# A change to a kernel

A Trainium2 kernel in raw Bass. Each change is traced through the code before it is run; then its result is given, and at the end why.

## The reference

~~~python
import numpy as np
import jax
import jax.numpy as jnp
def _softmax(x, axis=-1):
    return jax.nn.softmax(x, axis=axis)
def _gelu(x):
    return jax.nn.gelu(x, approximate=True)
def _silu(x):
    return jax.nn.silu(x)
def _sigmoid(x):
    return jax.nn.sigmoid(x)
def _layernorm(x, axis=-1, eps=1e-5):
    m = jnp.mean(x, axis=axis, keepdims=True)
    v = jnp.var(x, axis=axis, keepdims=True)
    return (x - m) / jnp.sqrt(v + eps)
def _scatter_add(tgt, idx, src, axis=0):
    return tgt.at[idx].add(src)
def _segment_sum(src, seg, n):
    return jax.ops.segment_sum(src, seg, n)
kernel_name = 'mk_adj_preln_d1_adj_256_5315cd'
def setup_inputs(seed: int = 0):
    np.random.seed(seed)
    _w = jnp.asarray
    def _rec_inputs():
        import jax
        import jax.numpy as jnp
        _gk = jax.random.key(seed)
        x = -0.0005207 + 1.001 * jax.random.normal(jax.random.fold_in(_gk, 1), (8192, 256), jnp.float32)
        _a = jax.random.bernoulli(jax.random.fold_in(_gk, 2), 0.00390625, (8192, 8192))
        adj = _a.astype(jnp.int32)
        return x, adj
    x, adj = _rec_inputs()
    def _L0_gnn_setup():
        import jax, jax.numpy as jnp
        import numpy as np
        N, F_IN, F_OUT = (8192, 256, 256)
        ALPHA = 0.2
        NEG = -9000000000000000.0
        key = jax.random.key(seed)
        k1, k2, k3, k4, k5 = jax.random.split(key, 5)
        h = jax.random.normal(k1, (N, F_IN), dtype=jnp.float32)
        adj = jax.random.randint(k2, (N, N), 0, 2, dtype=jnp.int32)
        W_w = jax.random.normal(k3, (F_IN, F_OUT), dtype=jnp.float32) / np.sqrt(F_IN)
        W_b = jax.random.normal(k4, (F_OUT,), dtype=jnp.float32) * 0.01
        a = jax.random.normal(k5, (2 * F_OUT, 1), dtype=jnp.float32) / np.sqrt(2 * F_OUT)
        return {'h': h, 'adj': adj, 'W_w': W_w, 'W_b': W_b, 'a': a}
    _L0_gnn_all = _L0_gnn_setup()
    _L0_gnn_in = {k: v for k, v in _L0_gnn_all.items() if k in ('W_w', 'W_b', 'a', )}
    del _L0_gnn_all
    return {
        "x": x,
        "adj": adj,
        "L0_gnn_W_w": _L0_gnn_in["W_w"],
        "L0_gnn_W_b": _L0_gnn_in["W_b"],
        "L0_gnn_a": _L0_gnn_in["a"],
    }
def reference(x, adj, L0_gnn_W_w, L0_gnn_W_b, L0_gnn_a):
    import jax
    import jax.numpy as jnp
    def _L0_gnn_ref(h, adj, W_w, W_b, a):
        import jax, jax.numpy as jnp
        import numpy as np
        N, F_IN, F_OUT = (8192, 256, 256)
        ALPHA = 0.2
        NEG = -9000000000000000.0
        Wh = h @ W_w + W_b
        a1 = a[:F_OUT, 0]
        a2 = a[F_OUT:, 0]
        e = jax.nn.leaky_relu((Wh @ a1)[:, None] + (Wh @ a2)[None, :], negative_slope=ALPHA)
        attention = jnp.where(adj > 0, e, NEG)
        attention = jax.nn.softmax(attention, axis=1)
        h_prime = attention @ Wh
        return h_prime
    h = jnp.maximum(_layernorm(x, axis=-1), 0.0)
    x = x + _L0_gnn_ref(h, adj, L0_gnn_W_w, L0_gnn_W_b, L0_gnn_a)
    return x
_drawn_inputs = setup_inputs
def setup_inputs(seed=0):
    import zlib
    import numpy as np
    out = dict(_drawn_inputs(seed))
    spreads = {}
    factors = {'L0_gnn_W_b': 6.633}
    for name, (base, spread) in spreads.items():
        noise = np.random.default_rng([zlib.crc32(name.encode()), seed]).standard_normal(out[name].shape)
        drawn = base * np.exp(spread * noise) if base else spread * noise
        out[name] = jnp.asarray(drawn.astype(out[name].dtype))
    for name, factor in factors.items():
        out[name] = (out[name] * factor).astype(out[name].dtype)
    return out
~~~

## The kernel

This version passes the check below. Parts that the changes do not touch are left out, as marked.

~~~python
import concourse.bass as bass
from concourse import mybir
from contextlib import ExitStack
from math import log
F32 = mybir.dt.float32
F16 = mybir.dt.float16
BF16 = mybir.dt.bfloat16
I32 = mybir.dt.int32
U8 = mybir.dt.uint8
ALU = mybir.AluOpType
ACT = mybir.ActivationFunctionType
AX = mybir.AxisListType
P = 128
QP = 32
NQ = P // QP
SLOPE = 0.2
GAIN = (1.0 - SLOPE) / SLOPE
EPS = 1e-5
EXPONENT = 0x7F800000
HEADROOM = 2.0 ** 11
TOP_WEIGHT = 2.0 ** -2
SCALE = 2.0 ** 14
TINY = 2.0 ** -100
RSQRT_SEED = float(0x5F3759DF)
ROOT_ABOVE = float(0x1FC00000)
def gat_layer(nc, x, adj, W_w, W_b, a, out):
    N, F = x.shape
    F1 = F + 1
    F2 = F + 2
    NB = N // P
    R = 1024
    NS = N // R
    M = R // P
    H = M // 2
    NC = 4
    Y = NB // NC
    CW = Y // 4
    NI = Y // 2
    NK = NB // 2
    SETS = 8
    SQ = R // QP // SETS
    NSET = NC * SETS
    R8 = 12
    RING = 4
    KF = F // P
    PAIRS = NB // 2
    WH = 6
    GROUPS = [(0, 0, 1, 0), (0, 1, 2, 4)] + [(b // Y, b % Y // 4, b % Y // 4 + 2, b) for b in range(8, NB, 8)]
    STATS_AT = [None, None, (0, 2), (2, 2)] + [(4 * g - 12, 4) for g in range(4, 9)]
    STEPS = 12
    XG = Y
    x_cols = x.rearrange("(a k w c e) f -> a k c w (e f)", a=NQ, k=NC, w=CW, c=QP)
    x_rows = x.rearrange("(s h m p) f -> s h p m f", h=2, m=H, p=P)
    out_rows = out.rearrange("(s h m p) f -> s h p m f", h=2, m=H, p=P)
    adj_v = adj.rearrange("(s n q r) (a k j) -> s n k a r q j", n=SETS, q=SQ, r=QP, a=NQ, k=NC)
    q_dram = nc.dram_tensor("q_rows", [NS, R], F32)
    q_store = q_dram.ap().rearrange("s r -> (s r)").rearrange("(a z c e) -> a c z e", a=NQ, z=NC * CW, c=QP)
    ctx = ExitStack()
    with ctx:
        def sb(name, shape, dt):
            return ctx.enter_context(nc.sbuf_tensor(name, shape, dt))
        def sem(name):
            return ctx.enter_context(nc.semaphore(name))
        X = sb("X", [P, NB, F2], F32)
        X16 = X[:, :, :].bitcast(F16).rearrange("p b (k f) -> p b k f", k=2)
        rows8 = sb("adj_rows8", [P, R8, SQ, 4 * QP * CW], U8)
        cols8 = sb("adj_cols8", [P, 2, CW, R, 4], U8)
        xr = sb("xr", [P, 2, H, F], F32)
        none = sb("rows_without_edge", [P, M], F32)
        part_mean = sb("part_mean", [P, F], F32)
        r_j = sb("r_j", [P, NB], F32)
        r_2 = r_j[:, :].rearrange("p (k e) -> p k e", e=2)
        c_j = sb("c_j", [P, NB], F32)
        sigma = sb("sigma", [P, NB // 2], F32)
        rden = sb("rden", [P, M], F32)
        EB = 2 * RING
        work = sb("work", [P, 2 * RING * R + EB * R + R], F32)
        Wt = work[:, 0:2 * RING * R].rearrange("p (u e i) -> p u e i", u=RING, e=2)
        Et = work[:, 2 * RING * R:(2 * RING + EB) * R].bitcast(F16).rearrange("p (b k i) -> p b k i", b=EB, k=2)
        q_odd = sb("q_odd", [P, R], F32)
        q_bc = [work[:, (2 * RING + EB) * R:], q_odd[:, :]]
        x_in = work[:, 0:NB * F].rearrange("p (b f) -> p b f", b=NB)
        scratch = xr[:, :, :, :].rearrange("p k m f -> p (k m f)")
        hT = cols8[:, 1].rearrange("p w i e -> p (w i e)").bitcast(F32)[:, 0:4 * F].rearrange("p (k c n) -> p k c n", k=2, c=KF)
        hs = scratch[:, 0:KF * PAIRS].rearrange("p (c n) -> p c n", c=KF)
        ones = scratch[:, 512:640]
        a_row = scratch[:, 640:1152].rearrange("p (n f) -> p n f", n=2)
        hb = scratch[:, 640:896]
        prod = scratch[:, 1152:1408]
        st = scratch[:, 1408:1504].rearrange("p (n v) -> p n v", n=XG)
        mv = scratch[:, 1504:1536].rearrange("p (n v) -> p n v", n=XG)
# ... lines 92 to 95 left out
        s_t = scratch[:, 1824:1952].rearrange("p (b n) -> p b n", n=2)
# ... lines 97 to 99 left out
        mean = sb("mean_hw", [P, F], F32)
        Wx = q_odd[:, 0:KF * F2].rearrange("p (k f) -> p k f", k=KF)
        bias = q_odd[:, KF * F2:(KF + 1) * F2]
        ident = q_odd[:, (KF + 1) * F2:(KF + 1) * F2 + P]
        t_j = sb("t_j", [P, NB], F32)
        z_j = sb("z_j", [P, NB], F32)
        q_j = sb("q_j", [P, NB], F32)
# ... lines 107 to 109 left out
        GROUP = [max(g for g in range(len(GROUPS)) if GROUPS[g][3] <= b) for b in range(NB)]
        acc = ctx.enter_context(nc.psum_tensor("acc", [P, M, 512], F32))
        ps_hT = [acc[:, 0, :], acc[:, 1, :]]
        ps_wh = acc[:, 2:2 + WH, :]
        ps_sum = acc[:, 7, 0:1]
        ps_top = acc[:, 0, :]
        ps_mean = acc[:, 1, :]
        s_par = sem("params_loaded")
        s_bias = sem("bias_loaded")
        s_x = [sem(f"x_loaded{k}") for k in range(len(GROUPS))]
        s_rows = [sem(f"adj_loaded{k}") for k in range(R8)]
        s_q0 = sem("first_q_stored")
        s_qst = sem("q_stored")
        s_q = sem("q_loaded")
        s_xr = [sem(f"x_rows_loaded{k}") for k in range(2)]
        s_xb = [sem(f"x_rows_and_bias{k}") for k in range(2)]
        s_out = [sem(f"out_stored{k}") for k in range(2)]
# ... lines 127 to 141 left out
        s_whp = sem("wh_in_psum")
        s_st = sem("s_t_read")
# ... lines 144 to 148 left out
        s_X = sem("X_ready")
# ... lines 150 to 152 left out
        s_dg = sem("extremes_on_diagonal")
        s_top = sem("extremes_of_all_ready")
        s_zt = sem("exponents_ready")
        s_exp = sem("exps_ready")
        s_qn = sem("q_ready")
        s_rf = sem("r_and_sigma_ready")
        s_hb = sem("mean_h_ready")
        s_tot = sem("mean_wh_in_psum")
        s_mean = sem("mean_wh_ready")
        s_T = sem("adj_transposed")
        s_W = sem("products_ready")
        s_M = sem("weights_ready")
        s_H = sem("weights_hi_ready")
        s_E = sem("weights_split")
        s_pe = sem("units_multiplied")
        s_fin = sem("acc_complete")
        s_rden = sem("rden_ready")
        s_ev = sem("acc_read")
        s_pm = sem("mean_part_ready")
        s_mn = sem("means_added")
        NPE = NK - 3
        block = ctx.enter_context(nc.Block())
        @block.sync
        def _(sp):
            def load_x(g):
                k, lo, hi, b = GROUPS[g]
                xk = x_in[:, k * Y:(k + 1) * Y, :].rearrange("p (w e) f -> p w (e f)", e=4)
                for q in range(NQ):
                    sp.dma_start(xk[QP * q:QP * (q + 1), lo:hi], x_cols[q, k][:, lo:hi]).then_inc(s_x[g], 16)
            load_x(0)
            for k in range(KF):
                sp.dma_start(Wx[:, k, 0:F], W_w[k * P:(k + 1) * P, :]).then_inc(s_par, 16)
            for k in range(2):
                sp.dma_start(a_row[:, k, :], a[k * F:(k + 1) * F, :].rearrange("f o -> o f").broadcast_to([P, F])).then_inc(s_par, 16)
            for g in range(1, len(GROUPS)):
                load_x(g)
            sp.dma_start(bias[:, 0:F], W_b.rearrange("(o f) -> o f", o=1).broadcast_to([P, F])).then_inc(s_bias, 16)
            def load_q(s):
                sp.dma_start(q_bc[s % 2], q_dram.ap()[s:s + 1, :].broadcast_to([P, R])).then_inc(s_q, 16)
            def load_xr(s, half):
                sp.dma_start(xr[:, half], x_rows[s, half]).then_inc(s_xr[half], 16)
            def store(s, half):
                sp.dma_start(out_rows[s, half], xr[:, half]).then_inc(s_out[half], 16)
            def store_q(q, lo, hi, done):
                sp.dma_start(q_store[q][:, lo:hi], q_j[QP * q:QP * (q + 1), 4 * lo:4 * hi].rearrange("p (z e) -> p z e", e=4)).then_inc(done, 16)
            NZ = NC * CW
            sp.wait_ge(s_qn, 1)
            store_q(0, 0, NZ // 2, s_q0)
            sp.wait_ge(s_q0, 16)
            load_q(0)
            store_q(0, NZ // 2, NZ, s_qst)
            for q in range(1, NQ):
                store_q(q, 0, NZ, s_qst)
            sp.wait_ge(s_qst, 16 * NQ)
            sp.wait_ge(s_X, NB)
            sp.wait_ge(s_mean, 1)
            for s in range(NS):
                if s + 1 < NS:
                    sp.wait_ge(s_W, NK * s + 1)
                    load_q(s + 1)
                if s:
                    for half in range(2):
                        sp.wait_ge(s_mn, M * s - H * (1 - half))
                        store(s - 1, half)
                for half in range(2):
                    if s:
                        sp.wait_ge(s_out[half], 16 * s)
                    load_xr(s, half)
            for half in range(2):
                sp.wait_ge(s_mn, M * NS - H * (1 - half))
                store(NS - 1, half)
            for half in range(2):
                sp.wait_ge(s_out[half], 16 * NS)
        @block.gpsimd
        def _(pool):
            nc.gpsimd.memset(ident, 0.0).then_inc(s_ident, 1)
            pool.wait_ge(s_ident, 1)
            nc.gpsimd.affine_select(out=ident, in_=ident, compare_op=ALU.not_equal, fill=1.0, base=0,
                                    pattern=[[-1, P]], channel_multiplier=1).then_inc(s_ident, 1)
            def normalise(b):
                pool.wait_ge(s_norm, GROUP[b] + 1)
                nc.gpsimd.tensor_scalar(x_in[:, b, :], x_in[:, b, :], rstd[:, b:b + 1], shift[:, b:b + 1],
                                        ALU.mult, ALU.add).then_inc(s_hp, 1)
            def load_quadrant(n, q):
                s, k, m = n // NSET, n % NSET // SETS, n % SETS
                pool.dma_start(rows8[QP * q:QP * (q + 1), n % R8], adj_v[s, m, k, q]).then_inc(s_rows[n % R8], 16)
            def load_adj(n):
                if n >= R8:
                    pool.wait_ge(s_T, n - R8 + 1)
                for q in range(NQ):
                    load_quadrant(n, q)
            def add_mean(s):
                pool.wait_ge(s_mean, 1)
                for m in range(M):
                    pool.wait_ge(s_ev, M * s + m + 1)
                    if M * s + m:
                        pool.wait_ge(s_mn, M * s + m)
                    nc.gpsimd.tensor_scalar(part_mean[:, :], mean[:, :], none[:, m:m + 1], None, ALU.mult).then_inc(s_pm, 1)
                    pool.wait_ge(s_pm, M * s + m + 1)
                    nc.gpsimd.tensor_tensor(xr[:, m // H, m % H, :], xr[:, m // H, m % H, :], part_mean[:, :], ALU.add).then_inc(s_mn, 1)
            def add_bias(s, half):
                pool.wait_ge(s_xr[half], 16 * s + 16)
                pool.dma_start(xr[:, half], W_b.rearrange("(o m f) -> o m f", o=1, m=1).broadcast_to([P, H, F]),
                               accum_op=ALU.add).then_inc(s_xb[half], 16)
            for b in range(4, NB):
                normalise(b)
                turn, at = divmod(b - 4, 3)
                if at < 2 and 2 * turn + at < NQ * SETS:
                    load_quadrant(*divmod(2 * turn + at, NQ))
            pool.wait_ge(s_q, 16)
            for n in range(SETS, NSET * NS):
                load_adj(n)
                if n >= NSET and n % NSET == R8 + 9:
                    add_mean(n // NSET - 1)
                if n % NSET == 2 * R8 + 3:
                    for half in range(2):
                        add_bias(n // NSET, half)
        @block.scalar
        def _(act):
            act.wait_ge(s_ones, 1)
            nc.scalar.activation(sc[:, 20:21], ones[:, 0:1], ACT.Exp)
            act.wait_ge(s_par, 16 * (KF + 2))
            nc.scalar.activation(prod, Wx[:, 0, 0:F], ACT.Square, accum_out=sc[:, 0:1])
            nc.scalar.activation(X[:, NB - 3, 0:F], Wx[:, 1, 0:F], ACT.Square, accum_out=sc[:, 1:2]).then_inc(s_wsq, 1)
            def normalise(b):
                act.wait_ge(s_norm, GROUP[b] + 1)
                nc.scalar.activation(x_in[:, b, :], x_in[:, b, :], ACT.Relu, scale=rstd[:, b:b + 1],
                                     bias=shift[:, b:b + 1]).then_inc(s_h, 1)
            def copy_hT(p):
                act.wait_ge(s_ht, 2 * p + 2)
                if p >= 2:
                    act.wait_ge(s_whp, 2 * p - 2)
                for c in range(KF):
                    nc.scalar.activation(hT[:, p % 2, c, :], ps_hT[p % 2][:, 2 * c * P:2 * c * P + 2 * P], ACT.Relu,
                                         accum_out=hs[:, c, p:p + 1]).then_inc(s_hT, 1)
            def column_exps(p):
                act.wait_ge(s_tt, p + 1)
                nc.scalar.activation(c_j[:, 2 * p:2 * p + 2], s_t[:, 2 * p:2 * p + 2, 1], ACT.Exp, scale=-1.0,
                                     bias=t_top[:, p:p + 1]).then_inc(s_cexp, 1)
            def x_high(b):
                act.wait_ge(s_cexp, b // 2 + 1)
                nc.scalar.mul(X16[:, b, 0, 0:F], ps_wh[:, b % WH, 0:F], c_j[:, b:b + 1]).then_inc(s_xhi, 1)
            for b in range(4):
                normalise(b)
            copy_hT(0)
            for p in range(PAIRS + 1):
                if p >= 2:
                    x_high(2 * p - 4)
                    x_high(2 * p - 3)
                if p >= 1:
                    column_exps(p - 1)
                if p + 1 < PAIRS:
                    copy_hT(p + 1)
            def product(g, i):
                s, k = g // NC, NI * (g % NC) + i
                if k == 0:
                    act.wait_ge(s_q, 16 * s + 16)
                before = NK * s + k - RING
                if before >= 0:
                    act.wait_ge(s_E, before + 1)
                for e in range(2):
                    ins = nc.scalar.mul(Wt[:, i % RING, e, :], q_bc[s % 2], r_j[:, 2 * k + e:2 * k + e + 1])
                ins.then_inc(s_W, 1)
            def high(g, i):
                s, k = g // NC, NI * (g % NC) + i
                act.wait_ge(s_M, NK * s + k + 1)
                before = NK * s + k - RING
                if before >= 0:
                    row, u = before // NK, before % NK
                    if u >= NK - 2:
                        act.wait_ge(s_fin, M * row + M)
                    else:
                        act.wait_ge(s_pe, NPE * row + max(u, 1))
                at = 2 * (i % RING)
                nc.scalar.mul(Et[:, at:at + 2, 0, :], Wt[:, i % RING], SCALE).then_inc(s_H, 1)
            act.wait_ge(s_zt, 1)
            nc.scalar.activation(q_j[:, :], z_j[:, :], ACT.Exp, scale=-GAIN)
            nc.scalar.activation(sc[:, 9:10], sc[:, 5:6], ACT.Exp, scale=GAIN).then_inc(s_exp, 1)
            act.wait_ge(s_zt, 2)
            nc.scalar.activation(r_j[:, :], t_j[:, :], ACT.Exp, scale=-GAIN)
            nc.scalar.activation(t_fac, t_top, ACT.Exp, scale=-1.0, bias=sc[:, 13:14]).then_inc(s_exp, 1)
            x_high(NB - 2)
            x_high(NB - 1)
            act.wait_ge(s_rf, 1)
            def between_rows(g):
                product(g, 5)
                high(g, 2)
            product(0, 0)
            product(0, 1)
            high(0, 0)
            product(0, 2)
            high(0, 1)
            product(0, 3)
            product(0, 4)
            for g in range(NC * NS):
                for i in range(NI):
                    later, at = divmod(NI * g + i + RING, NI)
                    if g == 0 and i == 0:
# ... lines 351 to 364 left out
        def _(dve):
            steps = [0]
            def step(ins):
                steps[0] += 1
                ins.then_inc(s_chain, 1)
                dve.wait_ge(s_chain, steps[0])
            nc.vector.memset(ones, 1.0).then_inc(s_ones, 1)
            def stats(g, lo, hi):
                b = GROUPS[g][3]
                dve.wait_ge(s_x[g], 16 * NQ)
                for n in range(lo, hi):
                    nc.vector.bn_stats(st[:, b % XG + n, :], x_in[:, b + n, :]).then_inc(s_bn, 1)
            def of_group(g):
                k, lo, hi, b = GROUPS[g]
                return b, 4 * (hi - lo)
            def variances(g, lo, hi):
                b, n = of_group(g)
                dve.wait_ge(s_bn, b + hi)
                for i in range(lo, hi):
                    ins = nc.vector.bn_aggr(mv[:, b % XG + i, :], st[:, b % XG + i, :])
                ins.then_inc(s_var, hi - lo)
            def root_step(g, k):
                b, n = of_group(g)
                a, v, y = newt[:, 0:n], var[:, 0:n], rstd[:, b:b + n]
                mean_x, var_x = mv[:, b % XG:b % XG + n, 0], mv[:, b % XG:b % XG + n, 1]
                if k == 0:
                    dve.wait_ge(s_var, b + n)
                    ins = nc.vector.tensor_scalar(v, var_x, EPS, None, ALU.add)
                else:
                    dve.wait_ge(s_root, (STEPS - 1) * g + k)
                    if k == 1:
                        ins = nc.vector.tensor_scalar(y.bitcast(I32), v.bitcast(I32), -0.5, RSQRT_SEED, ALU.mult, ALU.add)
                    elif k == STEPS - 1:
                        nc.vector.scalar_tensor_tensor(out=shift[:, b:b + n], in0=mean_x, scalar=-1.0, in1=y,
                                                       op0=ALU.mult, op1=ALU.mult).then_inc(s_norm, 1)
                        dve.wait_ge(s_norm, g + 1)
                        return
                    elif k % 3 == 2:
                        ins = nc.vector.scalar_tensor_tensor(out=a, in0=y, scalar=-0.5, in1=y, op0=ALU.mult, op1=ALU.mult)
                    elif k % 3 == 0:
                        ins = nc.vector.tensor_tensor(a, a, v, ALU.mult)
                    else:
                        ins = nc.vector.scalar_tensor_tensor(out=y, in0=a, scalar=1.5, in1=y, op0=ALU.add, op1=ALU.mult)
                ins.then_inc(s_root, 1)
            def read_s_t(p):
                dve.wait_ge(s_whp, 2 * p + 2)
                at = 2 * p % WH
                nc.vector.tensor_copy(s_t[:, 2 * p:2 * p + 2, :], ps_wh[:, at:at + 2, F:F2]).then_inc(s_st, 1)
            def greater_t(p):
                dve.wait_ge(s_st, p + 1)
                nc.vector.tensor_scalar(t_top[:, p:p + 1], s_t[:, 2 * p, 1:2], s_t[:, 2 * p + 1, 1:2], sc[:, 12:13],
                                        ALU.min, ALU.add).then_inc(s_tt, 1)
            def x_low(b):
                dve.wait_ge(s_xhi, b + 1)
                nc.vector.scalar_tensor_tensor(out=X16[:, b, 1, 0:F], in0=ps_wh[:, b % WH, 0:F], scalar=c_j[:, b:b + 1],
                                               in1=X16[:, b, 0, 0:F], op0=ALU.mult, op1=ALU.subtract).then_inc(s_X, 1)
            def inverse_power(o, v, top_value):
                step(nc.vector.tensor_scalar(o.bitcast(I32), v.bitcast(I32), EXPONENT, EXPONENT, ALU.bitwise_and, ALU.bitwise_xor))
                step(nc.vector.tensor_scalar(o, o, top_value, None, ALU.mult))
            def norms_at_once(g):
                b, n = of_group(g)
                variances(g, 0, n)
                for k in range(STEPS):
                    root_step(g, k)
# ... lines 429 to 444 left out
            def bounds():
                dve.wait_ge(s_sq, 1)
                nc.vector.tensor_copy(sc[:, 2:3], ps_sum).then_inc(s_sqr, 1)
                dve.wait_ge(s_sqr, 1)
                step(nc.vector.tensor_scalar(sc[:, 3:4].bitcast(I32), sc[:, 2:3].bitcast(I32), 0.5, ROOT_ABOVE, ALU.mult, ALU.add))
                step(nc.vector.tensor_scalar(sc[:, 3:4], sc[:, 3:4], float(F) ** 0.5, 1.0, ALU.mult, ALU.max))
                inverse_power(sc[:, 8:9], sc[:, 3:4], 2.0 * HEADROOM)
                nc.vector.tensor_scalar(sc[:, 12:13], sc[:, 8:9].bitcast(I32), log(2.0) * 2.0 ** -23, -127.0 * log(2.0), ALU.mult, ALU.add).then_inc(s_lnx, 1)
                dve.wait_ge(s_lnx, 1)
            def norms(p, turn):
                for g in range(2, len(GROUPS)):
                    at, turns = STATS_AT[g]
                    each = 8 // turns
                    n = p - at
                    if turn == 0 and 1 <= n < turns + (g > 2):
                        variances(g, each * n - each, each * n)
                    if turn == 1 and 0 <= n < turns:
                        stats(g, each * n, each * n + each // 2)
                    if turn == 2 and 0 <= n < turns:
                        stats(g, each * n + each // 2, each * n + each)
                    if g == 2 and turn == 4 and n == turns - 1:
                        variances(g, each * n, each * n + each)
                        for k in range(STEPS):
                            root_step(g, k)
                    step_now = 5 * (n - turns) + turn
                    if g > 2 and 0 <= step_now < STEPS:
                        root_step(g, step_now)
            def pair(p):
                norms(p, 0)
                if p >= 1:
                    read_s_t(p - 1)
                norms(p, 1)
                if p >= 1:
                    greater_t(p - 1)
                norms(p, 2)
                if p >= 2:
                    x_low(2 * p - 4)
                norms(p, 3)
                if p >= 2:
                    x_low(2 * p - 3)
                norms(p, 4)
            def bias_s_t():
                dve.wait_ge(s_bias, 16)
                for n in range(2):
                    ins = nc.vector.tensor_tensor_reduce(out=X[:, NB - 1 - n, 0:F], in0=bias[:, 0:F], in1=a_row[:, n, :],
                                                         scale=-SLOPE, scalar=0.0, op0=ALU.mult, op1=ALU.add,
                                                         accum_out=bias[:, F + n:F + n + 1])
                step(ins)
                step(nc.vector.tensor_tensor(sc[:, 24:25], bias[:, F:F + 1], bias[:, F + 1:F + 2], ALU.add))
            def transpose(g, m):
                n = SETS * g + m
                dve.wait_ge(s_rows[n % R8], 16 * NQ * (n // R8 + 1))
                if g > 1:
                    dve.wait_ge(s_M, NI * (g - 1))
                rows = cols8[:, g % 2, :, m * SQ * QP:(m + 1) * SQ * QP, :].rearrange("p w i e -> p w (i e)").bitcast(I32)
                nc.vector.transpose(rows.rearrange("p w (q r) -> p q w r", q=SQ),
                                    rows8[:, n % R8].bitcast(I32).rearrange("p q (w c) -> p q w c", w=CW)).then_inc(s_T, 1)
            first_groups()
            for p in range(PAIRS):
                pair(p)
                if p == 0:
                    bounds()
                if p == PAIRS - SETS - 1:
                    bias_s_t()
                if p >= PAIRS - SETS:
                    transpose(0, p - PAIRS + SETS)
            read_s_t(PAIRS - 1)
            dve.wait_ge(s_st, PAIRS)
            t_in = s_t[:, :, 1]
            nc.vector.tensor_reduce(ext[:, 0:1], t_in, AX.X, ALU.max)
            step(nc.vector.tensor_reduce(sc[:, 4:5], t_in, AX.X, ALU.min))
            nc.vector.tensor_scalar(ext[:, 1:2], sc[:, 4:5], -1.0, None, ALU.mult).then_inc(s_ext, 1)
            greater_t(PAIRS - 1)
            x_low(NB - 4)
            dve.wait_ge(s_extT, 1)
            step(nc.vector.tensor_reduce(sc[0:2, 21:22], ps_top[0:2, 0:P], AX.X, ALU.max))
            nc.vector.tensor_scalar(sc[0:2, 22:24], ident[0:2, 0:2], sc[0:2, 21:22], None, ALU.mult).then_inc(s_dg, 1)
            x_low(NB - 3)
            dve.wait_ge(s_top, 1)
# ... lines 524 to 526 left out
            step(nc.vector.tensor_scalar(z_j[:, :], s_t[:, :, 0], sc[:, 24:25], sc[:, 10:11], ALU.add, ALU.max))
            nc.vector.tensor_scalar(z_j[:, :], z_j[:, :], top[:, 1:2], top[:, 0:1], ALU.min, ALU.add).then_inc(s_zt, 1)
            nc.vector.tensor_scalar(sc[:, 13:14], sc[:, 12:13], top[:, 1:2], None, ALU.subtract)
            nc.vector.tensor_scalar(t_j[:, :], t_in, top[:, 0:1], None, ALU.subtract).then_inc(s_zt, 1)
            dve.wait_ge(s_exp, 1)
            inverse_power(sc[:, 14:15], sc[:, 9:10], TOP_WEIGHT)
            nc.vector.tensor_scalar(q_j[:, :], q_j[:, :], sc[:, 14:15], None, ALU.mult).then_inc(s_qn, 1)
            dve.wait_ge(s_exp, 2)
            nc.vector.tensor_scalar(sigma[:, :], t_fac, sc[:, 14:15], None, ALU.mult)
            for e in range(2):
                ins = nc.vector.tensor_tensor(r_2[:, :, e], r_2[:, :, e], t_fac, ALU.mult)
            ins.then_inc(s_rf, 1)
            dve.wait_ge(s_rf, 1)
            x_low(NB - 2)
            x_low(NB - 1)
            dve.wait_ge(s_hT, KF * PAIRS)
            step(nc.vector.tensor_reduce(h_sum[:, :], hs, AX.X, ALU.add))
            for c in range(KF):
                ins = nc.vector.tensor_scalar(hb[:, c * P:(c + 1) * P], ones, h_sum[:, c:c + 1], 1.0 / N, ALU.mult, ALU.mult)
            ins.then_inc(s_hb, 1)
            dve.wait_ge(s_cexp, PAIRS)
            step(nc.vector.tensor_copy(X16[:, :, 0, F], c_j[:, :]))
            nc.vector.tensor_tensor(X16[:, :, 1, F], c_j[:, :], X16[:, :, 0, F], ALU.subtract).then_inc(s_den, 1)
            dve.wait_ge(s_tot, 1)
            nc.vector.tensor_copy(mean[:, :], ps_mean[:, 0:F]).then_inc(s_mean, 1)
            def weights(g, i):
                k = NI * (g % NC) + i
                dve.wait_ge(s_W, NI * g + i + 1)
                dve.wait_ge(s_T, SETS * (g + 1))
                edges = cols8[:, g % 2, i // 2, :, 2 * (i % 2):2 * (i % 2) + 2].rearrange("p i e -> p e i")
                slot = Wt[:, i % RING]
                nc.vector.scalar_tensor_tensor(out=slot, in0=slot, scalar=sigma[:, k:k + 1], in1=edges,
                                               op0=ALU.max, op1=ALU.min).then_inc(s_M, 1)
            def low(g, i):
                dve.wait_ge(s_H, NI * g + i + 1)
                at = 2 * (i % RING)
                nc.vector.scalar_tensor_tensor(out=Et[:, at:at + 2, 1, :], in0=Wt[:, i % RING], scalar=SCALE,
                                               in1=Et[:, at:at + 2, 0, :], op0=ALU.mult, op1=ALU.subtract).then_inc(s_E, 1)
            def finish(s, half):
                lo = H * half
                dve.wait_ge(s_fin, M * s + (lo + H))
                dve.wait_ge(s_xb[half], 16 * s + 16)
                step(nc.vector.tensor_scalar(rden[:, lo:lo + H], acc[:, lo:lo + H, F], TINY, None, ALU.max))
                if s:
                    dve.wait_ge(s_mn, M * s + (lo + H - M))
                nc.vector.tensor_scalar(none[:, lo:lo + H], rden[:, lo:lo + H], TINY, None, ALU.is_equal)
                nc.vector.reciprocal(rden[:, lo:lo + H], rden[:, lo:lo + H]).then_inc(s_rden, 1)
                dve.wait_ge(s_rden, 2 * s + (half + 1))
                for m in range(lo, lo + H):
                    nc.vector.scalar_tensor_tensor(out=xr[:, half, m - lo, :], in0=acc[:, m, 0:F], scalar=rden[:, m:m + 1],
                                                   in1=xr[:, half, m - lo, :], op0=ALU.mult, op1=ALU.add).then_inc(s_ev, 1)
            def turn(g, m):
                if g + 1 < NC * NS:
                    transpose(g + 1, m)
            def chunk(g):
                for i in range(NI - 1):
                    weights(g, i + 1)
                    low(g, i)
                    turn(g, i)
                turn(g, NI - 1)
                if g + 1 < NC * NS:
                    weights(g + 1, 0)
                low(g, NI - 1)
            def chunk_after_last(g):
                weights(g, 1)
                low(g, 0)
                turn(g, 0)
                weights(g, 2)
                low(g, 1)
                weights(g, 3)
                turn(g, 1)
                finish(g // NC - 1, 0)
                weights(g, 4)
                finish(g // NC - 1, 1)
                weights(g, 5)
                low(g, 2)
                turn(g, 2)
                low(g, 3)
                weights(g, 6)
                turn(g, 3)
                low(g, 4)
                turn(g, 4)
                weights(g, 7)
                low(g, 5)
                turn(g, 5)
                low(g, 6)
                turn(g, 6)
                turn(g, 7)
                weights(g + 1, 0)
                low(g, 7)
            weights(0, 0)
            for g in range(NC * NS):
                if g and g % NC == 0:
                    chunk_after_last(g)
                else:
                    chunk(g)
            for half in range(2):
                finish(NS - 1, half)
                dve.wait_ge(s_ev, M * NS - H * (1 - half))
                for m in range(H * half, H * half + H):
                    nc.vector.scalar_tensor_tensor(out=xr[:, half, m - H * half, :], in0=mean[:, :], scalar=none[:, m:m + 1],
                                                   in1=xr[:, half, m - H * half, :], op0=ALU.mult, op1=ALU.add).then_inc(s_mn, 1)
        @block.tensor
        def _(pe):
            pe.wait_ge(s_ident, 2)
            def transpose_h(p):
                if p >= 2:
                    pe.wait_ge(s_hT, KF * (p - 1))
                for e in range(2):
                    b = 2 * p + e
                    if b < 4:
                        pe.wait_ge(s_h, b + 1)
                    else:
                        pe.wait_ge(s_hp, b - 3)
                    for c in range(KF):
                        ins = nc.tensor.transpose(ps_hT[p % 2][:, (2 * c + e) * P:(2 * c + e + 1) * P], x_in[:, b, c * P:(c + 1) * P], ident)
                    ins.then_inc(s_ht, 1)
            def project(b):
                p, e = b // 2, b % 2
                pe.wait_ge(s_hT, KF * (p + 1))
                if b >= WH:
                    pe.wait_ge(s_X, b - WH + 1)
                for c in range(KF):
                    ins = nc.tensor.matmul(ps_wh[:, b % WH, 0:F2], hT[:, p % 2, c, e * P:(e + 1) * P], Wx[:, c, :],
                                           start=(c == 0), stop=(c == KF - 1))
                ins.then_inc(s_whp, 1)
# ... lines 653 to 658 left out
            pe.wait_ge(s_bound, 1)
            nc.tensor.matmul(ps_sum, ones, sc[:, 16:17], start=True, stop=True).then_inc(s_sq, 1)
            for p in range(1, PAIRS):
                if p + 1 < PAIRS:
                    transpose_h(p + 1)
                for b in (2 * p, 2 * p + 1):
                    if b == 5:
                        pe.wait_ge(s_sqr, 1)
                    project(b)
            pe.wait_ge(s_ext, 1)
            nc.tensor.matmul(ps_top[0:2, 0:P], ext[:, :], ident, start=True, stop=True).then_inc(s_extT, 1)
            pe.wait_ge(s_dg, 1)
            nc.tensor.matmul(ps_top[:, P:P + 2], ones[0:2, :], sc[0:2, 22:24], start=True, stop=True).then_inc(s_top, 1)
            pe.wait_ge(s_hb, 1)
            for c in range(KF):
                ins = nc.tensor.matmul(ps_mean[:, 0:F], hb[:, c * P:(c + 1) * P], Wx[:, c, 0:F], start=(c == 0), stop=(c == 1))
            ins.then_inc(s_tot, 1)
            pe.wait_ge(s_mean, 1)
            pe.wait_ge(s_X, NB)
            pe.wait_ge(s_den, 1)
            def part(m, k, e, n, first=False, last=False):
                return nc.tensor.matmul(acc[:, m, 0:F1], Et[:, 2 * (k % RING) + e, 1 if n == 2 else 0, m * P:(m + 1) * P],
                                        X16[:, 2 * k + e, 1 if n == 1 else 0, 0:F1], start=first, stop=last)
            def first_units(s):
                pe.wait_ge(s_E, NK * s + 2)
                for m in range(M):
                    pe.wait_ge(s_ev, M * s + (m + 1 - M))
                    for k in range(2):
                        for e in range(2):
                            for n in range(3):
                                ins = part(m, k, e, n, first=(k == 0 and e == 0 and n == 0))
                ins.then_inc(s_pe, 1)
            def unit(s, k):
                pe.wait_ge(s_E, NK * s + (k + 1))
                for e in range(2):
                    for m in range(M):
                        for n in range(3):
                            ins = part(m, k, e, n, first=(s == 0 and k == 0 and e == 0 and n == 0))
                return ins
            def last_units(s):
                pe.wait_ge(s_E, NK * s + NK)
                for m in range(M):
                    for k in range(NK - 2, NK):
                        for e in range(2):
                            for n in range(3):
                                ins = part(m, k, e, n, last=(k == NK - 1 and e == 1 and n == 2))
                    ins.then_inc(s_fin, 1)
            unit(0, 0)
            unit(0, 1).then_inc(s_pe, 1)
            for s in range(NS):
                if s:
                    first_units(s)
                for k in range(2, NK - 2):
                    unit(s, k).then_inc(s_pe, 1)
                last_units(s)
_INS = ["x", "adj", "L0_gnn_W_w", "L0_gnn_W_b", "L0_gnn_a"]
def kernel(**inputs):
# ... lines 716 to 720 left out
    for name in _INS:
        arr = np.ascontiguousarray(inputs[name])
        arrays[f"in_{name}"] = arr
        args.append(nc.dram_tensor(f"in_{name}", arr.shape, mybir.dt.from_np(arr.dtype), kind="ExternalInput").ap())
    out = nc.dram_tensor("out", arrays["in_x"].shape, F32, kind="ExternalOutput").ap()
# ... lines 726 to 729 left out
~~~

## The check

Each version is built for the chip and then run in the instruction-level simulator with its race detector on. The run must end, and the outputs must be finite and agree with the reference within bounds. A version can fail by a data race, a semaphore race, a deadlock, NaN or inf, wrong values, a read of memory that it has not written, or a refusal by the build. The simulator fills memory that was never written with NaN and refuses most reads of bytes that still belong to an earlier tile.

## Change 1, to the kernel above

~~~diff
--- before.py
+++ after.py
@@ -48,6 +48,7 @@
     GROUPS = [(0, 0, 1, 0), (0, 1, 2, 4)] + [(b // Y, b % Y // 4, b % Y // 4 + 2, b) for b in range(8, NB, 8)]
     STATS_AT = [None, None, (0, 2), (2, 2)] + [(4 * g - 12, 4) for g in range(4, 9)]
     STEPS = 12
+    AHEAD = 10
     XG = Y
     x_cols = x.rearrange("(a k w c e) f -> a k c w (e f)", a=NQ, k=NC, w=CW, c=QP)
     x_rows = x.rearrange("(s h m p) f -> s h p m f", h=2, m=H, p=P)
@@ -82,6 +83,7 @@
         x_in = work[:, 0:NB * F].rearrange("p (b f) -> p b f", b=NB)
         scratch = xr[:, :, :, :].rearrange("p k m f -> p (k m f)")
         hT = cols8[:, 1].rearrange("p w i e -> p (w i e)").bitcast(F32)[:, 0:4 * F].rearrange("p (k c n) -> p k c n", k=2, c=KF)
+        q_spread = cols8[0:QP, 1].rearrange("p w i e -> p (w i e)").bitcast(F32)[:, 4 * F:4 * F + R].rearrange("p (z c e) -> p z c e", c=QP, e=4)
         hs = scratch[:, 0:KF * PAIRS].rearrange("p (c n) -> p c n", c=KF)
         ones = scratch[:, 512:640]
         a_row = scratch[:, 640:1152].rearrange("p (n f) -> p n f", n=2)
@@ -114,6 +116,7 @@
         ps_sum = acc[:, 7, 0:1]
         ps_top = acc[:, 0, :]
         ps_mean = acc[:, 1, :]
+        ps_q = acc[:, 6:8, :]
         s_par = sem("params_loaded")
         s_bias = sem("bias_loaded")
         s_x = [sem(f"x_loaded{k}") for k in range(len(GROUPS))]
@@ -156,10 +159,16 @@
         s_exp = sem("exps_ready")
         s_qn = sem("q_ready")
         s_rf = sem("r_and_sigma_ready")
+        s_qm = sem("first_q_spread")
+        s_qp = sem("first_q_in_psum")
         s_hb = sem("mean_h_ready")
         s_tot = sem("mean_wh_in_psum")
         s_mean = sem("mean_wh_ready")
         s_T = sem("adj_transposed")
+        s_W0 = sem("first_blocks_products_ready")
+        s_M0 = sem("first_blocks_weights_ready")
+        s_H0 = sem("first_blocks_hi_ready")
+        s_E0 = sem("first_blocks_split")
         s_W = sem("products_ready")
         s_M = sem("weights_ready")
         s_H = sem("weights_hi_ready")
@@ -200,6 +209,7 @@
             store_q(0, 0, NZ // 2, s_q0)
             sp.wait_ge(s_q0, 16)
             load_q(0)
+            sp.wait_ge(s_q, 16)
             store_q(0, NZ // 2, NZ, s_qst)
             for q in range(1, NQ):
                 store_q(q, 0, NZ, s_qst)
@@ -207,22 +217,25 @@
             sp.wait_ge(s_X, NB)
             sp.wait_ge(s_mean, 1)
             for s in range(NS):
-                if s + 1 < NS:
-                    sp.wait_ge(s_W, NK * s + 1)
-                    load_q(s + 1)
                 if s:
                     for half in range(2):
                         sp.wait_ge(s_mn, M * s - H * (1 - half))
                         store(s - 1, half)
+                if s + 1 < NS:
+                    sp.wait_ge(s_W, NK * s + NK // 2)
+                    load_q(s + 1)
                 for half in range(2):
                     if s:
                         sp.wait_ge(s_out[half], 16 * s)
                     load_xr(s, half)
-            for half in range(2):
-                sp.wait_ge(s_mn, M * NS - H * (1 - half))
-                store(NS - 1, half)
-            for half in range(2):
-                sp.wait_ge(s_out[half], 16 * NS)
+            sp.wait_ge(s_mn, M * NS - H)
+            store(NS - 1, 0)
+            sp.wait_ge(s_mn, M * NS - 1)
+            sp.dma_start(out_rows[NS - 1, 1][:, 0:H - 1], xr[:, 1, 0:H - 1]).then_inc(s_out[1], 16)
+            sp.wait_ge(s_mn, M * NS)
+            sp.dma_start(out_rows[NS - 1, 1][:, H - 1:H], xr[:, 1, H - 1:H]).then_inc(s_out[1], 16)
+            sp.wait_ge(s_out[0], 16 * NS)
+            sp.wait_ge(s_out[1], 16 * NS + 16)
         @block.gpsimd
         def _(pool):
             nc.gpsimd.memset(ident, 0.0).then_inc(s_ident, 1)
@@ -257,10 +270,10 @@
             for b in range(4, NB):
                 normalise(b)
                 turn, at = divmod(b - 4, 3)
-                if at < 2 and 2 * turn + at < NQ * SETS:
+                if at < 2 and 2 * turn + at < NQ * AHEAD:
                     load_quadrant(*divmod(2 * turn + at, NQ))
             pool.wait_ge(s_q, 16)
-            for n in range(SETS, NSET * NS):
+            for n in range(AHEAD, NSET * NS):
                 load_adj(n)
                 if n >= NSET and n % NSET == R8 + 9:
                     add_mean(n // NSET - 1)
@@ -285,6 +298,10 @@
                 for c in range(KF):
                     nc.scalar.activation(hT[:, p % 2, c, :], ps_hT[p % 2][:, 2 * c * P:2 * c * P + 2 * P], ACT.Relu,
                                          accum_out=hs[:, c, p:p + 1]).then_inc(s_hT, 1)
+            def read_s_t(p):
+                act.wait_ge(s_whp, 2 * p + 2)
+                at = 2 * p % WH
+                nc.scalar.copy(s_t[:, 2 * p:2 * p + 2, :], ps_wh[:, at:at + 2, F:F2]).then_inc(s_st, 1)
             def column_exps(p):
                 act.wait_ge(s_tt, p + 1)
                 nc.scalar.activation(c_j[:, 2 * p:2 * p + 2], s_t[:, 2 * p:2 * p + 2, 1], ACT.Exp, scale=-1.0,
@@ -296,13 +313,15 @@
                 normalise(b)
             copy_hT(0)
             for p in range(PAIRS + 1):
+                if p >= 1:
+                    read_s_t(p - 1)
                 if p >= 2:
                     x_high(2 * p - 4)
                     x_high(2 * p - 3)
+                if p + 1 < PAIRS:
+                    copy_hT(p + 1)
                 if p >= 1:
                     column_exps(p - 1)
-                if p + 1 < PAIRS:
-                    copy_hT(p + 1)
             def product(g, i):
                 s, k = g // NC, NI * (g % NC) + i
                 if k == 0:
@@ -337,11 +356,23 @@
             def between_rows(g):
                 product(g, 5)
                 high(g, 2)
-            product(0, 0)
-            product(0, 1)
-            high(0, 0)
+            q_first = ps_q.rearrange("p h i -> p (h i)")
+            def first_product(b, q, done):
+                nc.scalar.mul(Wt[:, b // 2, b % 2, :], q, r_j[:, b:b + 1]).then_inc(done, 1)
+            def first_high(b, made, count, done):
+                act.wait_ge(made, count)
+                nc.scalar.mul(Et[:, b, 0, :], Wt[:, b // 2, b % 2, :], SCALE).then_inc(done, 1)
+            act.wait_ge(s_qp, 1)
+            first_product(0, q_first, s_W0)
+            first_product(1, q_first, s_W)
+            first_high(0, s_M0, 1, s_H0)
+            act.wait_ge(s_q, 16)
+            first_product(2, q_bc[0], s_W0)
+            first_high(1, s_M, 1, s_H)
+            first_product(3, q_bc[0], s_W)
+            first_high(2, s_M0, 2, s_H0)
+            first_high(3, s_M, 2, s_H)
             product(0, 2)
-            high(0, 1)
             product(0, 3)
             product(0, 4)
             for g in range(NC * NS):
@@ -406,10 +437,6 @@
                     else:
                         ins = nc.vector.scalar_tensor_tensor(out=y, in0=a, scalar=1.5, in1=y, op0=ALU.add, op1=ALU.mult)
                 ins.then_inc(s_root, 1)
-            def read_s_t(p):
-                dve.wait_ge(s_whp, 2 * p + 2)
-                at = 2 * p % WH
-                nc.vector.tensor_copy(s_t[:, 2 * p:2 * p + 2, :], ps_wh[:, at:at + 2, F:F2]).then_inc(s_st, 1)
             def greater_t(p):
                 dve.wait_ge(s_st, p + 1)
                 nc.vector.tensor_scalar(t_top[:, p:p + 1], s_t[:, 2 * p, 1:2], s_t[:, 2 * p + 1, 1:2], sc[:, 12:13],
@@ -471,12 +498,10 @@
                         root_step(g, step_now)
             def pair(p):
                 norms(p, 0)
-                if p >= 1:
-                    read_s_t(p - 1)
                 norms(p, 1)
+                norms(p, 2)
                 if p >= 1:
                     greater_t(p - 1)
-                norms(p, 2)
                 if p >= 2:
                     x_low(2 * p - 4)
                 norms(p, 3)
@@ -508,7 +533,6 @@
                     bias_s_t()
                 if p >= PAIRS - SETS:
                     transpose(0, p - PAIRS + SETS)
-            read_s_t(PAIRS - 1)
             dve.wait_ge(s_st, PAIRS)
             t_in = s_t[:, :, 1]
             nc.vector.tensor_reduce(ext[:, 0:1], t_in, AX.X, ALU.max)
@@ -531,6 +555,11 @@
             dve.wait_ge(s_exp, 1)
             inverse_power(sc[:, 14:15], sc[:, 9:10], TOP_WEIGHT)
             nc.vector.tensor_scalar(q_j[:, :], q_j[:, :], sc[:, 14:15], None, ALU.mult).then_inc(s_qn, 1)
+            dve.wait_ge(s_qn, 1)
+            Z = R // (4 * QP)
+            q_in = q_j[0:QP, 0:4 * Z].rearrange("p (z o e) -> p z o e", o=1, e=4).broadcast_to([QP, Z, QP, 4])
+            diagonal = ident[0:QP, 0:QP].rearrange("p (z c e) -> p z c e", z=1, e=1).broadcast_to([QP, Z, QP, 4])
+            nc.vector.tensor_tensor(q_spread, q_in, diagonal, ALU.mult).then_inc(s_qm, 1)
             dve.wait_ge(s_exp, 2)
             nc.vector.tensor_scalar(sigma[:, :], t_fac, sc[:, 14:15], None, ALU.mult)
             for e in range(2):
@@ -547,6 +576,8 @@
             dve.wait_ge(s_cexp, PAIRS)
             step(nc.vector.tensor_copy(X16[:, :, 0, F], c_j[:, :]))
             nc.vector.tensor_tensor(X16[:, :, 1, F], c_j[:, :], X16[:, :, 0, F], ALU.subtract).then_inc(s_den, 1)
+            for m in range(AHEAD - SETS):
+                transpose(1, m)
             dve.wait_ge(s_tot, 1)
             nc.vector.tensor_copy(mean[:, :], ps_mean[:, 0:F]).then_inc(s_mean, 1)
             def weights(g, i):
@@ -576,12 +607,14 @@
                     nc.vector.scalar_tensor_tensor(out=xr[:, half, m - lo, :], in0=acc[:, m, 0:F], scalar=rden[:, m:m + 1],
                                                    in1=xr[:, half, m - lo, :], op0=ALU.mult, op1=ALU.add).then_inc(s_ev, 1)
             def turn(g, m):
-                if g + 1 < NC * NS:
+                if g + 1 < NC * NS and SETS * g + m >= AHEAD - SETS:
                     transpose(g + 1, m)
             def chunk(g):
                 for i in range(NI - 1):
-                    weights(g, i + 1)
-                    low(g, i)
+                    if NI * g + i > 0:
+                        weights(g, i + 1)
+                    if NI * g + i > 1:
+                        low(g, i)
                     turn(g, i)
                 turn(g, NI - 1)
                 if g + 1 < NC * NS:
@@ -614,18 +647,45 @@
                 turn(g, 7)
                 weights(g + 1, 0)
                 low(g, 7)
-            weights(0, 0)
+            def first_weights(b, made, count, done):
+                dve.wait_ge(made, count)
+                dve.wait_ge(s_T, SETS)
+                k, e = b // 2, b % 2
+                nc.vector.scalar_tensor_tensor(out=Wt[:, k, e, :], in0=Wt[:, k, e, :], scalar=sigma[:, k:k + 1],
+                                               in1=cols8[:, 0, 0, :, b], op0=ALU.max, op1=ALU.min).then_inc(done, 1)
+            def first_low(b, made, count, done):
+                dve.wait_ge(made, count)
+                nc.vector.scalar_tensor_tensor(out=Et[:, b, 1, :], in0=Wt[:, b // 2, b % 2, :], scalar=SCALE, in1=Et[:, b, 0, :],
+                                               op0=ALU.mult, op1=ALU.subtract).then_inc(done, 1)
+            first_weights(0, s_W0, 1, s_M0)
+            first_weights(1, s_W, 1, s_M)
+            first_low(0, s_H0, 1, s_E0)
+            first_weights(2, s_W0, 2, s_M0)
+            first_low(1, s_H, 1, s_E)
+            first_weights(3, s_W, 2, s_M)
+            first_low(2, s_H0, 2, s_E0)
+            first_low(3, s_H, 2, s_E)
             for g in range(NC * NS):
                 if g and g % NC == 0:
                     chunk_after_last(g)
                 else:
                     chunk(g)
-            for half in range(2):
-                finish(NS - 1, half)
-                dve.wait_ge(s_ev, M * NS - H * (1 - half))
-                for m in range(H * half, H * half + H):
-                    nc.vector.scalar_tensor_tensor(out=xr[:, half, m - H * half, :], in0=mean[:, :], scalar=none[:, m:m + 1],
-                                                   in1=xr[:, half, m - H * half, :], op0=ALU.mult, op1=ALU.add).then_inc(s_mn, 1)
+            def finish_last(m):
+                dve.wait_ge(s_fin, M * (NS - 1) + m + 1)
+                if m % H == 0:
+                    dve.wait_ge(s_xb[m // H], 16 * NS)
+                step(nc.vector.tensor_scalar(rden[:, m:m + 1], acc[:, m, F:F1], TINY, None, ALU.max))
+                nc.vector.tensor_scalar(none[:, m:m + 1], rden[:, m:m + 1], TINY, None, ALU.is_equal)
+                step(nc.vector.reciprocal(rden[:, m:m + 1], rden[:, m:m + 1]))
+                row = xr[:, m // H, m % H, :]
+                nc.vector.scalar_tensor_tensor(out=row, in0=mean[:, :], scalar=none[:, m:m + 1], in1=row,
+                                               op0=ALU.mult, op1=ALU.add).then_inc(s_pm, 1)
+                dve.wait_ge(s_pm, M * (NS - 1) + m + 1)
+                nc.vector.scalar_tensor_tensor(out=row, in0=acc[:, m, 0:F], scalar=rden[:, m:m + 1], in1=row,
+                                               op0=ALU.mult, op1=ALU.add).then_inc(s_mn, 1)
+            dve.wait_ge(s_mn, M * (NS - 1))
+            for m in range(M):
+                finish_last(m)
         @block.tensor
         def _(pe):
             pe.wait_ge(s_ident, 2)
@@ -669,6 +729,12 @@
             nc.tensor.matmul(ps_top[0:2, 0:P], ext[:, :], ident, start=True, stop=True).then_inc(s_extT, 1)
             pe.wait_ge(s_dg, 1)
             nc.tensor.matmul(ps_top[:, P:P + 2], ones[0:2, :], sc[0:2, 22:24], start=True, stop=True).then_inc(s_top, 1)
+            pe.wait_ge(s_qm, 1)
+            pe.wait_ge(s_X, NB - 4)
+            for h in range(2):
+                ins = nc.tensor.matmul(ps_q[:, h, :], ones[0:QP, :], q_spread[:, 4 * h:4 * h + 4].rearrange("p z c e -> p (z c e)"),
+                                       start=True, stop=True)
+            ins.then_inc(s_qp, 1)
             pe.wait_ge(s_hb, 1)
             for c in range(KF):
                 ins = nc.tensor.matmul(ps_mean[:, 0:F], hb[:, c * P:(c + 1) * P], Wx[:, c, 0:F], start=(c == 0), stop=(c == 1))
@@ -688,13 +754,15 @@
                             for n in range(3):
                                 ins = part(m, k, e, n, first=(k == 0 and e == 0 and n == 0))
                 ins.then_inc(s_pe, 1)
+            def block_of_unit(k, e, first=False):
+                for m in range(M):
+                    for n in range(3):
+                        ins = part(m, k, e, n, first=(first and n == 0))
+                return ins
             def unit(s, k):
                 pe.wait_ge(s_E, NK * s + (k + 1))
-                for e in range(2):
-                    for m in range(M):
-                        for n in range(3):
-                            ins = part(m, k, e, n, first=(s == 0 and k == 0 and e == 0 and n == 0))
-                return ins
+                block_of_unit(k, 0)
+                return block_of_unit(k, 1)
             def last_units(s):
                 pe.wait_ge(s_E, NK * s + NK)
                 for m in range(M):
@@ -703,8 +771,14 @@
                             for n in range(3):
                                 ins = part(m, k, e, n, last=(k == NK - 1 and e == 1 and n == 2))
                     ins.then_inc(s_fin, 1)
-            unit(0, 0)
-            unit(0, 1).then_inc(s_pe, 1)
+            pe.wait_ge(s_E0, 1)
+            block_of_unit(0, 0, True)
+            pe.wait_ge(s_E, 1)
+            block_of_unit(0, 1)
+            pe.wait_ge(s_E0, 2)
+            block_of_unit(1, 0)
+            pe.wait_ge(s_E, 2)
+            block_of_unit(1, 1).then_inc(s_pe, 1)
             for s in range(NS):
                 if s:
                     first_units(s)
~~~

### Trace

1. The diff, hunk by hunk.
- `AHEAD = 10`: number of adjacency sets preloaded.
- `q_spread`: a new float view inside `cols8[0:QP, 1]`, floats 4F to 4F+R.
- `ps_q = acc[:, 6:8, :]`: PSUM banks 6 and 7.
- New semaphores `s_qm`, `s_qp`, `s_W0`, `s_M0`, `s_H0`, `s_E0`.
- SP: waits for `s_q` after `load_q(0)`; `load_q(s+1)` moves after the stores; the last store is split in two.
- Pool: `AHEAD` replaces `SETS` in preload and loop start.
- ACT: takes over `read_s_t`; `copy_hT` now precedes `column_exps`; the first two units are made block by block from `q_first` and `q_bc[0]`.
- DVE: `read_s_t` removed, `greater_t` later, `q_spread` written, `transpose(1, m)` for two m moved before the `s_tot` wait, `turn` and `chunk` skip what is done early, `first_weights`/`first_low`, `finish_last`.
- PE: two matmuls into `ps_q`; first units split by block.

2. Sizes. N=8192, NB=64, NC=4, Y=16, CW=4, R=1024, SQ=1024/32/8=4, NI=8, NK=32, M=8, H=4. `cols8` is [128, 2, 4, 1024, 4] bytes, so half 1 has 16384 bytes per partition and each w takes 4096. `hT` takes floats 0..1023, which is w=0. `q_spread` takes floats 1024..2047, which is bytes 4096..8191, exactly w=1, on partitions 0..31. Its shape is (z=8, c=32, e=4), and `q_in` has Z=1024/128=8. The shapes agree.

3. Legality. `q_in` and `diagonal` are SBUF operands starting at partition 0, with 4 dims each. The matmul has K=32 rows in `ones[0:QP]` and 4·128=512 moving columns, which is one bank per h. The ACT read `q_first` spans 1024 floats over two banks, and the page on errata allows several PSUM banks in one instruction.

4. Are banks 6 and 7 free for `ps_q`? `ps_wh` slot b%6 sits in bank 2+b%6, so banks 6 and 7 are slots 4 and 5, last used by b=58 and 59. PE waits `pe.wait_ge(s_X, NB - 4)`, which is 60, so `x_low(59)` is done. `x_low` 60..63 use banks 2..5. The later overwrite by `block_of_unit(0, 0, True)` waits `s_E0` at 1. `first_low(0)` follows `first_weights(1, s_W, 1, s_M)` on DVE, and that waits for the second read of `q_first`. Both reads precede the overwrite.

5. Is `q_spread` written before its read? DVE waits `s_qn` for `q_j`, then writes and raises `s_qm`; PE waits `pe.wait_ge(s_qm, 1)`. `hT` is not touched by it because w differs. The read side is ordered.

6. Who next writes the `q_spread` bytes? `transpose(1, m)` writes `cols8[:, 1, :, m*128:(m+1)*128, :]`, over all four w. For m=0 and w=1 that is bytes 4096..4607 of half 1; for m=1 it is 4608..5119. On partitions 0..31 these are the first two z entries of `q_spread`, read by the h=0 matmul. The question is whether anything makes these writes wait for `s_qp`.

7. DVE's waits between raising `s_qm` and `transpose(1, 0)`, in order:
- `s_exp` 2: raised by ACT before its `s_qp` wait.
- `s_rf` 1: raised by DVE itself.
- `x_low(NB - 2)` and `x_low(NB - 1)`: `s_xhi` 63 and 64, from `x_high` calls that ACT makes before `act.wait_ge(s_qp, 1)`.
- `s_hT` 64: all copies of the earlier loop.
- The `step` waits: own chain.
- `s_cexp` 32: earlier loop.
- inside the transpose: `s_rows[8]` and `s_rows[9]` at 64, from Pool's preload (AHEAD·NQ=40 quadrants). The `s_M` wait is only for g>1.

None comes after the two `ps_q` matmuls. `dve.wait_ge(s_tot, 1)`, which PE raises later in its order and which would have covered them, stands after the new loop `for m in range(AHEAD - SETS): transpose(1, m)`. On the other side PE waits for `s_qm` and `s_X` 60, both possibly met long before, and `s_hb` only after the matmuls. So the PE read of `q_spread` and the DVE overwrite have no order in either direction. The engines run separate instruction streams joined only by semaphores, as the Trainium skill's "The Big Picture" says. That DVE has several instructions in between is timing, not order.

8. Could hidden DVE lines 524 to 526 help? They stand before `z_j`, ahead of the `s_qm` write, so they cannot wait for the matmul that depends on it. The `hT` part is different: its last PE reader is `project(63)`, and DVE's `s_st` 32 comes from ACT's read after `s_whp` 64. That part is covered.

9. Early loop on ACT. At trip p=1 `read_s_t(0)` needs `s_whp` 2; at p=10 it needs 20, from `project(19)`, which waits `s_X` 14, made by `x_low` at pair 8. At p=32 it needs 64; `project(63)` waits `s_X` 58, and DVE's `x_low(57)` is in pair 30. No cycle appears. `copy_hT(p+1)` waits `s_whp` 2p, which does not depend on `column_exps(p-1)` of the same trip. Slot reuse is still behind `s_X`, through `s_xhi`, `s_cexp`, `s_tt` and `s_st`.

10. Counts in the first chunk. `s_W`, `s_M`, `s_H`, `s_E` each get two from blocks 1 and 3, as two units had given. `chunk(0)` skips `weights(0, 1)` and `low(0, 0)`, `low(0, 1)`; it starts at `weights(0, 2)` with `s_W` 3. `turn` skips flat indices 0 and 1, matching the two early transposes, so `s_T` stays in order. `s_pe` gets one from the split first units.

11. Tail. `s_mn` reaches 56 from Pool, then DVE adds 8. `s_pm` continues from 56. `s_out[1]` ends at 16·8+16=144, the value waited for. DVE's `finish_last` reads bank m after `s_fin` 56+m+1, and PE has left bank m then. No fault is found here.

12. The finding stands at step 7: two early transposes overwrite bytes that PE reads as `q_spread`, and the wait that would have ordered them is later. No certain fault precedes it. If the write happens after the read the values may be right, but the pair is unordered, so the race detector is expected to report it in the prologue.

Verdict before the run: it fails with a data race (chance of passing: 7 in 100).

### Result

The version failed with a data race.

~~~text
RaceCondition: Single-core race (core 0)
WRITE(adj_cols8) without proper synchronization with prior op READ(adj_cols8) which is PE instruction #260, but this WRITE is only synchronized with PE instructions through #259.
Prior Instruction I-7309 :  PE Matmult wait:S[X_ready]>=60 out=[dt.float32@acc_set+3072:[[4096, 128], [1, 512]]] in=[dt.float32@adj_cols8_set+5120:[[8192, 32], [1, 512]], dt.float32@xr_set+512:[[2048, 32], [1, 128]]] start_tensor_calc=True stop_tensor_calc=True tile_size=(32, 128) tile_position=(0, 0) 
Current Instruction I-4555 : DVE StreamTranspose wait:S[adj_loaded8]>=64 out=[dt.int32@adj_cols8_set+4096:[[8192, 128], [32, 4], [1024, 4], [1, 32]]] in=[dt.int32@adj_rows8_set+4096:[[6144, 128], [1, 512]]]  update:S[adj_transposed]++1
~~~

## Trying a fix

Step 7 found it: PE #260 (the h=0 matmul, bank 6, columns from float 5120) reads `q_spread`, and DVE's I-4555, `transpose(1, 0)`, overwrites it, ordered only through #259. `transpose(1, 1)` shares the slip. A wait for `s_qp` before the loop covers both.

~~~diff
--- before.py
+++ after.py
@@ -577,4 +577,5 @@
             step(nc.vector.tensor_copy(X16[:, :, 0, F], c_j[:, :]))
             nc.vector.tensor_tensor(X16[:, :, 1, F], c_j[:, :], X16[:, :, 0, F], ALU.subtract).then_inc(s_den, 1)
+            dve.wait_ge(s_qp, 1)
             for m in range(AHEAD - SETS):
                 transpose(1, m)
~~~

The increment of `s_qp` sits on the second `ps_q` matmul, so a count of 1 puts both reads of `q_spread` before the two early transposes. PE needs only `s_qm` and 60 of `s_X` there, which DVE has raised earlier, so no cycle arises. No count moves. The risk left is a fault in the block-by-block start, the moved loads or the tail that the race hid; steps 9 to 11 found none. Chance of passing: 88 in 100.

The patched version passed the check.

The run confirms that with `dve.wait_ge(s_qp, 1)` the check finds no race here or later; it was not run on a chip. The patch cures the fault, since the awaited increment follows both reads. It gives up the freedom of the two early transposes to start before the matmuls end, but they stay ahead of the `s_tot` wait. The same wait directly after `s_qm` is raised would also order them.

## Why change 1 failed

The rule, which the code and the Trainium skill's "The Big Picture" bear out, is that engines are ordered only through semaphores. Before the change, `transpose(1, m)` ran only in `chunk(0)`, below `dve.wait_ge(s_tot, 1)`, which stands behind all that PE does up to the mean matmuls.

A chip has the same hazard: a late PE read would take adjacency bytes as q. Whether it strikes depends on timing.

The trace in hindsight. Steps 6 and 7 decided it: the overlap at w=1, then the list of DVE waits between `s_qm` and the early transposes, none of them behind the matmuls.

The pass of the patched version closes, for the simulator, the bank reuse of step 4, the ACT loop of step 9, the counts of step 10 and the tail of step 11, since that version keeps those lines. By reading alone, step 10 stayed partly open, because the ACT loop after `product(0, 4)` is left out in part. Step 8 dealt with left-out lines by their position alone, which suffices.

To carry over. When work is moved ahead of a wait and a new temporary borrows the buffer that this work writes, list the waits left between the temporary's last reader on another engine and the moved write.
